# A change to a kernel

A Trainium2 kernel in Tile for eight cores. Each change is traced through the code before it is run; then its result is given, and at the end why.

## The inputs

From the reference program:

~~~python
kernel_name = 'mk_adj_resnorm_d2_adj_r2_0a1044'
~~~

The reference program's inputs, by name, type and shape, before any split over the cores:

~~~text
x: bfloat16 [128, 128, 128]
adj: bfloat16 [128, 128]
L0_gnn_Wg0: bfloat16 [128, 128]
L0_gnn_bg0: bfloat16 [128]
L0_gnn_Wg1: bfloat16 [128, 128]
L0_gnn_bg1: bfloat16 [128]
L0_gnn_Wih: bfloat16 [4, 512, 128]
L0_gnn_Whh: bfloat16 [4, 512, 128]
L0_gnn_bih: bfloat16 [4, 512]
L0_gnn_bhh: bfloat16 [4, 512]
L1_gnn_W: bfloat16 [3, 128, 128]
L1_gnn_bias: bfloat16 [128]
~~~

## The kernel

This version passes the check below.

~~~python
from contextlib import ExitStack
import concourse.bass as bass
import concourse.tile as tile
from concourse import mybir
from concourse.libnrt import (
    TRN2_NUM_CORES_PER_NODE,
    PhysicalAddress,
    get_dma_mask_from_physical,
    logical_to_physical_core_id,
)
from concourse.kernels.custom_comms.operand import DstId, remote_transfer
from concourse.masks import make_identity
BF = mybir.dt.bfloat16
F32 = mybir.dt.float32
ALU = mybir.AluOpType
ACT = mybir.ActivationFunctionType
P = 128
NB = 16
HB = 4
EPS = 1e-5
PE, AC, DV, PO, SP, DM = "PE", "ACT", "DVE", "POOL", "SP", "DMA"
OFF = (11.8, 17.6, 62.9, 38.9)
SOFF = {(1, 3): 30.2, (2, 2): -54.3, (3, 2): -25.0, (3, 4): -20.8, (3, 5): -21.2, (3, 0): 15.1, (2, 3): -18.0, (0, 3): 34.2, (1, 5): 1.2, (2, 0): 94.1, (2, 5): 11.1, (2, 1): -28.2, (2, 4): -13.8, (3, 1): 73.0, (0, 4): 12.0, (0, 5): -1.6, (0, 1): 67.2, (1, 2): 0.8, (0, 2): 60.0, (1, 1): 15.7, (3, 3): -48.3, (1, 4): 15.7, (1, 0): 20.7, (0, 0): -19.1}
PTR = {1: (), 2: (), 3: ()}
MODE = {(0, 1): 0, (0, 2): 0, (0, 3): 0, (1, 1): 0, (1, 2): 0, (1, 3): 0}
PEN = -0.12
PARTS = (2, 2, 2, 1)
COLD = 5.0
FILL = 0.6
ARMS = 512
LAT = {PE: 0.20, AC: 0.14, DV: 0.13, PO: 0.14, SP: 0.0, DM: 1.15}
class Bank:
    def __init__(self, kind="bank"):
        self.kind = kind
        self.readers = 0
        self.idx = None
        self.done = []
class Op:
    def __init__(self, impl, deps, alloc, free, off, name, at):
        self.impl, self.deps, self.alloc, self.free, self.off, self.name, self.at = impl, deps, alloc, free, off, name, at
        self.succ = []
        self.bl = 0.0
        self.end = None
        self.start = 0.0
        self.eng = None
class Sched:
    def __init__(self, pools):
        self.ops = []
        self.pools = pools
        self.off = None
    def add(self, impl, deps=(), alloc=(), free=(), name="", at=0.0, off=None):
        deps = [d for d in deps if d is not None]
        o = Op(impl, deps, alloc, free, self.off if off is None else off, name, at)
        for d in deps:
            d.succ.append(o)
        for b in free:
            b.readers += 1
        self.ops.append(o)
        return o
    def solve(self, off):
        for o in self.ops:
            o.end = None
            o.rdy = o.at
            for b in o.alloc:
                b.idx, b.done = None, []
        for o in reversed(self.ops):
            dur = min(v[0] for v in o.impl.values())
            o.bl = dur + max([0.15 + s.bl for s in o.succ], default=0.0)
        for o in self.ops:
            o.pr = o.bl + off(o.off)
        free_at = {e: 0.0 for e in (PE, AC, DV, PO, SP, DM)}
        banks = {k: [0.0] * n for k, n in self.pools.items()}
        wait = {o: len(o.deps) for o in self.ops}
        pend = [o for o in self.ops if not o.deps]
        INF = float("inf")
        order = []
        while pend:
            avail = {k: sorted(b for b in v if b is not None) for k, v in banks.items()}
            best, first = {}, {}
            for o in pend:
                t0 = o.rdy
                if o.alloc:
                    av = avail[o.alloc[0].kind]
                    if len(av) < len(o.alloc):
                        continue
                    t0 = max(t0, av[len(o.alloc) - 1])
                end = INF
                for e, (dur, _) in o.impl.items():
                    te = max(t0, free_at[e])
                    fe = te + dur + (PEN if e == AC else 0.0)
                    if fe < end:
                        end, t, e_ = fe, te, e
                best.setdefault(e_, []).append((t, o))
                first[e_] = min(first.get(e_, INF), t)
            e = min(first, key=first.get)
            t, o = max(((t, o) for t, o in best[e] if t <= first[e] + 0.03), key=lambda v: v[1].pr)
            o.eng, o.start, o.end = e, t, t + o.impl[e][0] * (2.0 if e == PE and t < COLD else 1.0)
            free_at[e] = o.end
            for b in o.alloc:
                b.idx = min((v, i) for i, v in enumerate(banks[b.kind]) if v is not None)[1]
                banks[b.kind][b.idx] = None
            for b in o.free:
                b.done.append(o.end + LAT[e])
                if len(b.done) == b.readers:
                    banks[b.kind][b.idx] = max(b.done)
            pend.remove(o)
            for n in o.succ:
                wait[n] -= 1
                n.rdy = max(n.rdy, o.end + (0.0 if e == PE and PE in n.impl else LAT[e]))
                if not wait[n]:
                    pend.append(n)
            order.append(o)
        assert len(order) == len(self.ops)
        order.sort(key=lambda o: o.start)
        return order
    @staticmethod
    def fill(order, fn):
        res, work, busy = [], [], 0.75
        for o in order:
            if o.eng == PE:
                while o.start - busy > 0.13:
                    d = 0.11 * (2.0 if busy < COLD else 1.0)
                    if busy >= COLD:
                        used = sum(max(0.0, e - max(s, busy - 3.4)) for s, e in work)
                        if used > FILL * 3.4:
                            busy += 0.05
                            continue
                    x = Op({PE: (d, fn)}, (), (), (), 0.0, "fill", 0.0)
                    x.eng, x.start, x.end = PE, busy, busy + d
                    res.append(x)
                    work.append((x.start, x.end))
                    busy += d
                busy = max(busy, o.end)
                work.append((o.start, o.end))
            res.append(o)
        return res
def mm(n, cols):
    return n * (0.513e-3 * cols + 0.003)
def act(cols, ps=True, ptr=False):
    return 0.833e-3 * cols + (0.05 if ps else 0.093) + (0.093 if ptr else 0)
def dvp(cols):
    return 1.04e-3 * cols + 0.066
def dvb(cols):
    return 0.52e-3 * cols + 0.068
def pol(cols):
    return 1.75e-3 * cols + 0.1
def input_shard_spec():
    return {"x": (("core_a", "core_b", "hbm"), None, None)}
def kernel(tc, ins, outs):
    nc = tc.nc
    out = outs[0]
    NH = NB // HB
    NP = NB // 2
    S = Sched({"bank": 7, "big": 36, "S": 10, "sm": 12, "W": 12})
    V, G, A_, T = nc.vector, nc.gpsimd, nc.scalar, nc.tensor
    with ExitStack() as es:
        cst = es.enter_context(tc.tile_pool(name="cst", bufs=1))
        pp = es.enter_context(tc.tile_pool(name="pp", bufs=1, space=bass.MemoryType.PSUM))
        psum = [pp.tile([P, 512], F32, name=f"bank{i}") for i in range(8)]
        def pb(b, *shape, dt=F32):
            ap = psum[b.idx][:]
            if dt != F32:
                ap = ap.bitcast(dt)
            n = 1
            for v in shape:
                n *= v
            ap = ap[:, 0:n]
            if len(shape) == 2:
                ap = ap.rearrange("p (a b) -> p a b", b=shape[1])
            return ap
        def ct(shape, name, dt=BF):
            return cst.tile(shape, dt, name=name)
        work = {k: [ct([P, n], f"{k}{i}") for i in range(S.pools[k])] for k, n in (("big", 512), ("S", 768), ("sm", 256), ("W", 1024))}
        es.enter_context(tc.manual_schedule())
        every = [ct([P, 8, 2 * P], f"every{h}") for h in range(NP)]
        adj_sb = ct([P, P], "adj_sb")
        x_sb = [ct([P, HB, P], f"x{h}") for h in range(NH)]
        wg0, wg1 = ct([P, P], "wg0"), ct([P, P], "wg1")
        bg0, bg1 = ct([P, P], "bg0"), ct([P, P], "bg1")
        brow = ct([P, 4, P], "brow")
        w1, b1 = ct([P, 3, P], "w1"), ct([P, P], "b1")
        wst = {}
        ld = {}
        clock = [1.3]
        def load(eng, key, dst, src, dur):
            eng.dma_start(out=dst, in_=src)
            clock[0] += dur
            ld[key] = S.add({SP: (0.0, None)}, at=clock[0] + 1.0, name=f"ld{key}")
        def xsrc(h):
            return ins["x"][h * HB:(h + 1) * HB].rearrange("b t f -> t b f")
        def wload(eng, nm, p):
            t = ct([P, 4, P], f"st{nm}{p}")
            load(eng, (nm, p), t[:], ins["L0_gnn_" + nm][p].rearrange("(g r) f -> r g f", r=P), 0.73)
            wst[nm, p] = t
        warm = ct([P, 512], "warm")
        V.memset(warm[:], 0.0)
        wa = ct([P, 1], "wa")
        ident = ct([P, P], "ident")
        make_identity(nc, ident[:])
        V.memset(bg0[:], 0.0)
        V.memset(brow[:], 0.0)
        load(nc.sync, "adj", adj_sb[:], ins["adj"][:, :], 0.19)
        load(nc.scalar, ("x", 0), x_sb[0][:], xsrc(0), 0.75)
        load(nc.sync, ("x", 1), x_sb[1][:], xsrc(1), 0.73)
        load(nc.scalar, "wg0", wg0[:], ins["L0_gnn_Wg0"][:, :], 0.19)
        A_.activation(wa[:], warm[:, 0:1], ACT.Sigmoid)
        load(nc.sync, "wg1", wg1[:], ins["L0_gnn_Wg1"][:, :], 0.19)
        load(nc.gpsimd, "bg0", bg0[0:2, :], ins["L0_gnn_bg0"][:].partition_broadcast(2), 0.0)
        load(nc.gpsimd, "bg1", bg1[:], ins["L0_gnn_bg1"][:].partition_broadcast(P), 0.19)
        wload(nc.sync, "Wih", 0)
        for j, nm in enumerate(("bih", "bhh")):
            load(nc.gpsimd, nm, brow[4 * j:4 * j + 4], ins["L0_gnn_" + nm].rearrange("p (g r) -> g p r", r=P), 0.3)
        load(nc.sync, ("x", 2), x_sb[2][:], xsrc(2), 0.73)
        wload(nc.sync, "Wih", 1)
        wload(nc.sync, "Whh", 1)
        load(nc.sync, ("x", 3), x_sb[3][:], xsrc(3), 0.73)
        for p in (2, 3):
            wload(nc.sync, "Wih", p)
            wload(nc.sync, "Whh", p)
        load(nc.sync, "w1", w1[:], ins["L1_gnn_W"].rearrange("k f o -> f k o"), 0.55)
        load(nc.sync, "b1", b1[:], ins["L1_gnn_bias"][:].partition_broadcast(P), 0.19)
        negp = ct([2, 1], "negp", F32)
        G.iota(negp[:], pattern=[[0, 1]], base=0, channel_multiplier=-1, allow_small_or_imprecise_dtypes=True)
        ones = ct([P, P], "ones")
        V.memset(ones[:], 1.0)
        cc = es.enter_context(tc.collective(
            replica_groups=[list(range(8))], shared_outs=[e[:] for e in every], sems=NP))
        def simple(eng, dur, fn, deps=(), **kw):
            return S.add({eng: (dur, fn)}, deps, **kw)
        def evac(cols, fa, fd, deps, bank, dd=None, name="evac"):
            return S.add({AC: (act(cols), fa), DV: (dvp(cols) if dd is None else dd, fd)}, deps, free=[bank], name=name)
        b = Bank()
        adjT = ct([P, P], "adjT")
        o = simple(PE, 0.11, lambda b=b: T.transpose(pb(b, P, dt=BF), adj_sb[:], ident[:]), [ld["adj"]], alloc=[b],
                   name="adjT", at=2.1)
        o_adjT = evac(P, lambda b=b: A_.copy(adjT[:], pb(b, P, dt=BF)), lambda b=b: V.tensor_copy(adjT[:], pb(b, P, dt=BF)),
                      [o], b, 0.14)
        rs = ct([P, P], "rs")
        rhi = ct([2, P], "rhi")
        G.memset(rs[:], 0.0)
        b = Bank()
        o = simple(PE, 0.1, lambda b=b: T.matmul(pb(b, P)[0:2], lhsT=ones[:, 0:2], rhs=adjT[:], start=True, stop=True),
                   [o_adjT], alloc=[b], name="rs")
        o = simple(DV, 0.2, lambda b=b: V.tensor_copy(rhi[:], pb(b, P)[0:2]), [o], name="rhi")
        o_rs = simple(DV, 0.2, lambda b=b: V.scalar_tensor_tensor(
            out=rs[0:2], in0=rhi[:], scalar=negp[:, 0:1], in1=pb(b, P)[0:2], op0=ALU.mult, op1=ALU.add),
            [o], free=[b], name="rs2")
        sel = ct([P, 4], "sel")
        oh = ct([P, 4, 256], "oh")
        biasT = ct([P, 4, 4], "biasT", F32)
        o_sel = simple(PO, 0.15, lambda: G.tensor_add(sel[:], ident[:, 0:4], ident[:, 4:8]), at=2.5, name="sel")
        o_oh = None
        for k, gate in enumerate((1, 0, 3, 2)):
            o_oh = simple(PO, 0.4, lambda k=k, gate=gate: G.tensor_copy(
                oh[:, k, :], sel[:, gate:gate + 1].to_broadcast([P, 256])), [o_sel, o_oh], name="oh")
        b = Bank()
        def f(b=b):
            for p in range(4):
                T.matmul(pb(b, 4, 4)[:, p, :], lhsT=brow[:, p, :], rhs=sel[:], start=True, stop=True)
        pbias = Bank()
        def f(b=pbias):
            v = pb(b, 4, 4)
            for p in range(4):
                T.matmul(v[:, p, :], lhsT=brow[:, p, :], rhs=sel[:], start=True, stop=True)
        o = simple(PE, 0.1, f, [o_sel, ld["bih"], ld["bhh"]], alloc=[pbias], name="biasT")
        o_bias = simple(DV, 0.1, lambda: V.tensor_copy(biasT[:], pb(pbias, 4, 4)), [o], free=[pbias], name="biasT")
        wT, o_w = {}, {}
        for (nm, p), t in wst.items():
            wt = ct([P, 4, P], f"T{nm}{p}")
            b = Bank()
            def f(b=b, t=t):
                v = pb(b, 4, P, dt=BF)
                for g in range(4):
                    T.transpose(v[:, g, :], t[:, g, :], ident[:])
            o = simple(PE, mm(4, P), f, [ld[nm, p]], alloc=[b], at=2.1, name=f"tr{nm}{p}")
            o_w[nm, p] = evac(512, lambda b=b, wt=wt: A_.copy(wt[:], pb(b, 4, P, dt=BF)),
                              lambda b=b, wt=wt: V.tensor_copy(wt[:], pb(b, 4, P, dt=BF)), [o], b, 0.335, name=f"ev{nm}{p}")
            wT[nm, p] = wt
        xc = [ct([P, HB, P], f"xc{h}") for h in range(NH)]
        o_xc = []
        for h in range(NH):
            src, prev, w = x_sb[h], ld["x", h], P
            while w > 1:
                w //= 2
                dst = ct([P, HB, w], f"sx{h}_{w}", F32)
                prev = simple(PO, 0.18 + 1.75e-3 * HB * w, lambda src=src, dst=dst, w=w: G.tensor_add(
                    dst[:], src[:, :, 0:w], src[:, :, w:2 * w]), [prev], name="sx")
                src = dst
            mx = ct([P, HB], f"mx{h}", F32)
            prev = simple(PO, 0.2, lambda src=src, mx=mx: G.tensor_scalar(
                out=mx[:], in0=src[:, :, 0], scalar1=1.0 / P, scalar2=None, op0=ALU.mult), [prev], name="mx")
            o_xc.append(simple(PO, 1.0, lambda h=h, mx=mx: G.tensor_sub(
                xc[h][:], x_sb[h][:], mx[:].unsqueeze(2).to_broadcast([P, HB, P])), [prev], name="xc"))
        cen = ct([P, P], "cen")
        mhalf = ct([P, 2], "mhalf", F32)
        ez = ct([P, 2, 192], "ez")
        am = ct([P, 3, P], "am")
        ar = ct([P, 3, 2, 64], "ar")
        wc = ct([P, 3, P], "wc")
        b1c = ct([P, P], "b1c")
        one0 = ct([P, P], "one0")
        G.memset(one0[:], 0.0)
        G.memset(one0[0:1, :], 1.0)
        o_late = [simple(PO, 0.05, lambda: G.memset(mhalf[:], -0.5), at=2.5)]
        o_late.append(simple(PO, 0.5, lambda: G.tensor_scalar(out=cen[:], in0=ident[:], scalar1=-1.0 / P, scalar2=None,
                                                              op0=ALU.add), at=2.5))
        o = simple(PO, 0.35, lambda: G.memset(ez[:], 0.0), at=2.5)
        for j in range(2):
            o = simple(PO, 0.18, lambda j=j: G.tensor_copy(ez[:, j, 64:128],
                                                           ident[:].rearrange("p (m j) -> p j m", j=2)[:, j, :]), [o])
        o_late.append(o)
        o_ar = []
        for k, (op, sg_) in enumerate(((ALU.is_equal, 1), (ALU.is_gt, 1), (ALU.is_gt, -1))):
            o = simple(PO, 0.24, lambda k=k, op=op, sg_=sg_: G.affine_select(
                out=am[:, k, :], in_=adjT[:], pattern=[[-sg_, P]], compare_op=op, fill=0.0, base=0,
                channel_multiplier=sg_), [o_adjT])
            o_ar.append(simple(PO, 0.24, lambda k=k: G.tensor_copy(
                ar[:, k], am[:, k, :].rearrange("p (m j) -> p j m", j=2)), [o]))
        ws, wm = ct([P, 3], "ws", F32), ct([P, 3], "wm", F32)
        bs, bm = ct([P, 1], "bs", F32), ct([P, 1], "bm", F32)
        o = simple(DV, 0.47, lambda: V.reduce_sum(ws[:], w1[:], axis=mybir.AxisListType.X), [ld["w1"]])
        o = simple(DV, 0.07, lambda: V.tensor_scalar_mul(wm[:], ws[:], 1.0 / P), [o])
        o_late.append(simple(PO, 0.8, lambda: G.tensor_sub(wc[:], w1[:], wm[:].unsqueeze(2).to_broadcast([P, 3, P])), [o]))
        o = simple(DV, 0.2, lambda: V.reduce_sum(bs[:], b1[:], axis=mybir.AxisListType.X), [ld["b1"]])
        o = simple(DV, 0.07, lambda: V.tensor_scalar_mul(bm[:], bs[:], 1.0 / P), [o])
        o_b1 = simple(PO, 0.4, lambda: G.tensor_sub(b1c[:], b1[:], bm[:].to_broadcast([P, P])), [o])
        H = [ct([P, 2 * HB, P], f"H{g}") for g in range(2)]
        def gnn(hh, parts):
            g, h = divmod(hh, 2)
            xs = x_sb[hh]
            xa, h1, y1 = [ct([P, HB, P], f"{n}{hh}") for n in ("xa", "h1", "y1")]
            nb = HB // parts
            n = nb * P
            res = []
            def v2(t, c):
                return t[:, c * nb:(c + 1) * nb, :]
            for c in range(parts):
                bk = [Bank() for _ in range(4)]
                bb = range(c * nb, (c + 1) * nb)
                def f(bk=bk, bb=bb):
                    for i, b in enumerate(bb):
                        T.matmul(pb(bk[0], nb, P)[:, i, :], lhsT=xs[:, b, :], rhs=adjT[:], start=True, stop=True)
                o = simple(PE, mm(nb, P), f, [ld["x", hh], o_adjT], alloc=[bk[0]], name="xa")
                o = evac(n, lambda bk=bk, c=c: A_.copy(v2(xa, c), pb(bk[0], nb, P)),
                         lambda bk=bk, c=c: V.tensor_copy(v2(xa, c), pb(bk[0], nb, P)), [o], bk[0])
                def f(bk=bk, c=c):
                    T.matmul(pb(bk[1], nb, P), lhsT=wg0[:], rhs=v2(xa, c), start=True, stop=False)
                    T.matmul(pb(bk[1], nb, P), lhsT=bg0[:], rhs=rs[:].unsqueeze(1).to_broadcast([P, nb, P]), start=False, stop=True)
                o = simple(PE, mm(2, n), f, [o, o_rs, ld["wg0"], ld["bg0"]], alloc=[bk[1]], name="h1")
                o = evac(n, lambda bk=bk, c=c: A_.activation(v2(h1, c), pb(bk[1], nb, P), ACT.Relu),
                         lambda bk=bk, c=c: V.tensor_scalar_max(v2(h1, c), pb(bk[1], nb, P), 0.0), [o], bk[1])
                def f(bk=bk, bb=bb):
                    for i, b in enumerate(bb):
                        T.matmul(pb(bk[2], nb, P)[:, i, :], lhsT=h1[:, b, :], rhs=wg1[:], start=True, stop=True)
                o = simple(PE, mm(nb, P), f, [o, ld["wg1"]], alloc=[bk[2]], name="y1")
                o = simple(DV, dvp(n), lambda bk=bk, c=c: V.tensor_add(
                    v2(y1, c), pb(bk[2], nb, P), bg1[:].unsqueeze(1).to_broadcast([P, nb, P])),
                    [o, ld["bg1"]], free=[bk[2]], name="y1")
                def f(bk=bk, bb=bb):
                    for i, b in enumerate(bb):
                        T.matmul(pb(bk[3], nb, P)[:, i, :], lhsT=y1[:, b, :], rhs=adjT[:], start=True, stop=True)
                o = simple(PE, mm(nb, P), f, [o], alloc=[bk[3]], name="H")
                hd = H[g][:, h * HB + c * nb:h * HB + (c + 1) * nb, :]
                res.append(evac(n, lambda bk=bk, hd=hd: A_.activation(hd, pb(bk[3], nb, P), ACT.Relu),
                                lambda bk=bk, hd=hd: V.tensor_scalar_max(hd, pb(bk[3], nb, P), 0.0), [o], bk[3]))
            return res
        class Work(Bank):
            def __call__(self):
                return work[self.kind][self.idx]
        def cell(p, xin, o_x, hprev, o_h, cg, o_c, hout, n, nb, hfree, halloc, o_p=None):
            first = hprev is None
            fi, uv, cn = Work("W"), Work("W"), Work("W")
            so, th = Work("big"), Work("big")
            def two(t):
                return t()[:, 0:2 * n].rearrange("p (k n) -> p k n", n=n)
            dst = {1: lambda: two(fi)[:, 0, :], 0: lambda: two(fi)[:, 1, :], 2: lambda: two(cg)[:, 1, :],
                   3: lambda: so()[:, 0:n]}
            oa, last = {}, None
            for gate in ((0, 2, 3) if first else (1, 0, 2, 3)):
                bk = Bank()
                ga = {1: [fi], 0: [fi] if first else [], 2: [cg] if first else [], 3: [so]}[gate]
                def f1(bk=bk, gate=gate):
                    T.matmul(pb(bk, 512)[:, 0:n], lhsT=wT["Wih", p][:, gate, :], rhs=xin, start=True, stop=first)
                def f2(bk=bk, gate=gate):
                    T.matmul(pb(bk, 512)[:, 0:n], lhsT=wT["Whh", p][:, gate, :], rhs=hprev(), start=False, stop=True)
                def f3(bk=bk, gate=gate):
                    A_.activation(dst[gate](), pb(bk, 512)[:, 0:n], ACT.Tanh if gate == 2 else ACT.Sigmoid,
                                  bias=biasT[:, p, gate:gate + 1])
                o = simple(PE, mm(1, n), f1, [o_w["Wih", p], o_p] + o_x, alloc=[bk], name=f"x{p}")
                if not first:
                    o = simple(PE, mm(1, n), f2, [o, o_w["Whh", p], o_h], free=[hfree], name=f"h{p}")
                oa[gate] = simple(AC, act(n, ptr=True), f3, [o, o_bias] + ([oa[1]] if gate == 0 and not first else []),
                                  alloc=ga, free=[bk], name=f"a{p}{gate}")
            if first:
                oc = simple(DV, dvb(n), lambda: V.tensor_mul(two(cn)[:, 0, :], two(fi)[:, 1, :], two(cg)[:, 1, :]),
                            [oa[0], oa[2]], alloc=[cn], free=[fi, cg], name="c")
            else:
                ou = simple(DV, dvb(2 * n), lambda: V.tensor_mul(two(uv), two(fi), two(cg)), [oa[1], oa[0], oa[2], o_c],
                            alloc=[uv], free=[fi, cg], name="uv")
                oc = simple(DV, dvb(n), lambda: V.tensor_add(two(cn)[:, 0, :], two(uv)[:, 0, :], two(uv)[:, 1, :]), [ou],
                            alloc=[cn], free=[uv], name="c")
            ot = simple(AC, act(n, ps=False), lambda: A_.activation(th()[:, 0:n], two(cn)[:, 0, :], ACT.Tanh), [oc],
                        alloc=[th], free=[cn], name="th")
            oh_ = simple(DV, dvb(n), lambda: V.tensor_mul(
                hout(), so()[:, 0:n].rearrange("p (b w) -> p b w", b=nb),
                th()[:, 0:n].rearrange("p (b w) -> p b w", b=nb)), [ot, oa[3]], alloc=halloc, free=[so, th], name="h")
            return cn, oc, oh_, oa[0]
        def cellm(hh, p, xin, o_x, hprev, o_h, cg, o_c, hout, nw, hfree, halloc, o_p):
            n = HB * nw
            first = hprev is None
            s0 = 1 if first else 0
            split = 4 if 4 * n <= 512 else 3 if 3 * n <= 512 else 2
            bks = [Bank()] if split == 4 else [Bank(), Bank()]
            order = [(k, gate) for k, gate in enumerate((1, 0, 3, 2)) if k >= s0]
            def gv(lo, hi):
                b, o = (0, 0) if hi <= split else (1, split)
                return pb(bks[b], 512)[:, (lo - o) * n:(hi - o) * n].rearrange("p (k n) -> p k n", n=n)
            def f1():
                opened = set()
                def opens(k):
                    b = 0 if k < split else 1
                    new = b not in opened
                    opened.add(b)
                    return new
                for lo, hi in ((s0, split), (split, 4)):
                    hi = min([hi] + [k for k in PTR[p] if k >= lo])
                    if lo < hi:
                        T.matmul(gv(lo, hi), lhsT=brow[:, p, :], rhs=oh[:, lo:hi, 0:n], start=opens(lo), stop=False,
                                 skip_group_check=True)
                for k, gate in order:
                    T.matmul(gv(k, k + 1)[:, 0, :], lhsT=wT["Wih", p][:, gate, :], rhs=xin, start=opens(k), stop=first,
                             skip_group_check=True)
            def f2():
                for k, gate in order:
                    T.matmul(gv(k, k + 1)[:, 0, :], lhsT=wT["Whh", p][:, gate, :], rhs=hprev(), start=False, stop=True,
                             skip_group_check=True)
            o = simple(PE, mm(2 * len(order) - len(PTR[p]), n), f1, [o_w["Wih", p], o_oh, o_p] + o_x, alloc=bks, name=f"X{p}")
            if not first:
                o = simple(PE, mm(4, n), f2, [o, o_w["Whh", p], o_h], free=[hfree], name=f"H{p}")
            s_, cn, th, uv = Work("S"), Work("big"), Work("sm"), Work("big")
            ga = [cg] if first else []
            def sv(lo, hi):
                return s_()[:, lo * n:hi * n].rearrange("p (k n) -> p k n", n=n)
            def cv(t):
                return t()[:, 0:2 * n].rearrange("p (k n) -> p k n", n=n)
            def sig(lo, hi, **kw):
                return simple(AC, act((hi - lo) * n), lambda: A_.activation(sv(lo, hi), gv(lo, hi), ACT.Sigmoid), [o],
                              free=[bks[0 if hi <= split else 1]], name=f"S{p}", **kw)
            if split == 2:
                o1 = sig(s0, 2, alloc=[s_])
                o1b = None
            else:
                o1 = o1b = sig(s0, 3, alloc=[s_])
            def kw(k):
                return {"bias": biasT[:, p, (1, 0, 3, 2)[k]:(1, 0, 3, 2)[k] + 1]} if k in PTR[p] else {}
            o2 = simple(AC, act(n, ptr=3 in PTR[p]), lambda: A_.activation(cv(cg)[:, 1, :], gv(3, 4)[:, 0, :], ACT.Tanh,
                                                                           **kw(3)), [o, o_bias], alloc=ga,
                        free=[bks[-1]], name=f"g{p}")
            if split == 2:
                o1b = S.add({AC: (act(n, ptr=2 in PTR[p]), lambda: A_.activation(
                    sv(2, 3)[:, 0, :], gv(2, 3)[:, 0, :], ACT.Sigmoid, **kw(2)))}, [o, o1, o_bias],
                            free=[bks[1]], name=f"S{p}")
            if first:
                oc = simple(DV, dvb(n), lambda: V.tensor_mul(cv(cn)[:, 0, :], sv(1, 2)[:, 0, :], cv(cg)[:, 1, :]), [o1, o2],
                            alloc=[cn], free=[s_, cg], name="c")
            else:
                o3 = simple(DV, dvb(2 * n), lambda: V.tensor_mul(cv(uv), sv(0, 2), cv(cg)), [o1, o2, o_c],
                            alloc=[uv], free=[s_, cg], name="uv")
                oc = simple(DV, dvb(n), lambda: V.tensor_add(cv(cn)[:, 0, :], cv(uv)[:, 0, :], cv(uv)[:, 1, :]), [o3],
                            alloc=[cn], free=[uv], name="c")
            ot = simple(AC, act(n, ps=False), lambda: A_.activation(th()[:, 0:n], cv(cn)[:, 0, :], ACT.Tanh), [oc],
                        alloc=[th], free=[cn], name="th")
            oh_ = simple(DV, dvb(n), lambda: V.tensor_mul(
                hout(), s_()[:, 2 * n:3 * n].rearrange("p (b w) -> p b w", b=HB),
                th()[:, 0:n].rearrange("p (b w) -> p b w", b=HB)), [ot, o1b], alloc=halloc, free=[s_, th], name="h")
            return cn, oc, oh_, o1
        def lstm1(hh, o):
            hs = H[hh // 2][:, HB * (hh % 2):HB * (hh % 2 + 1), :]
            return cell(0, hs, o, None, None, Work("W"), None, lambda: hs, 512, HB, None, ())[2]
        def lstm(hh, p, o, joint):
            g = hh // 2
            s = p + 1
            nw = P // s
            nb = 2 * HB if joint else HB
            lo = 0 if joint else HB * (hh % 2)
            win = H[g][:, lo:lo + nb, 0:nw * s].rearrange("p b (w s) -> p b w s", s=s)
            hp, oh_, oc, hw, o_p = None, None, None, None, None
            cg = Work("W" if joint else "big")
            for k in range(s):
                if k == s - 1:
                    ho, ht = lambda k=k: win[:, :, :, k], None
                else:
                    ht = Work("big" if joint else "sm")
                    ho = lambda ht=ht: ht()[:, 0:nb * nw].rearrange("p (b w) -> p b w", b=nb)
                if joint:
                    cg, oc, oh_, o_p = cell(p, win[:, :, :, k], o, hp, oh_, cg, oc, ho, nb * nw, nb, hw, [ht] if ht else [], o_p)
                else:
                    cg, oc, oh_, o_p = cellm(hh, p, win[:, :, :, k], o, hp, oh_, cg, oc, ho, nw, hw, [ht] if ht else [], o_p)
                hp, hw = ho, ht
            return oh_
        def rstd(bk, dep, nm):
            stt, mv = ct([P, 2, 6], f"stt{nm}", F32), ct([P, 2, 2], f"mv{nm}", F32)
            ve, r = ct([P, 2], f"ve{nm}", F32), ct([P, 2], f"r{nm}", F32)
            os_ = []
            for b in range(2):
                def fd(b=b):
                    V.bn_stats(out=stt[:, b, :], in_=pb(bk, 2, P)[:, b, :])
                    V.bn_aggr(out=mv[:, b, :], in_=stt[:, b, :])
                def fa(b=b):
                    A_.activation(junk[:, b, :], pb(bk, 2, P)[:, b, :], ACT.Square, scale=float(P) ** -0.5,
                                  accum_out=mv[:, b, 1:2])
                os_.append(S.add({DV: (0.34, fd), AC: (0.25, fa)}, [dep], name="bn"))
            o = simple(DV, 0.07, lambda: V.tensor_scalar(out=ve[:], in0=mv[:, :, 1], scalar1=EPS, scalar2=None, op0=ALU.add),
                       os_, name="ve")
            return r, simple(PO, 0.67, lambda: G.tensor_tensor(out=r[:], in0=ve[:], in1=mhalf[:], op=ALU.pow),
                             [o, o_late[0]], name="pow")
        def scaled(dst, bk, r, deps, nm):
            def fd():
                V.tensor_mul(dst[:], pb(bk, 2, P), r[:].unsqueeze(2).to_broadcast([P, 2, P]))
            def fa():
                for b in range(2):
                    A_.activation(dst[:, b, :], pb(bk, 2, P)[:, b, :], ACT.Copy, scale=r[:, b:b + 1])
            return S.add({DV: (dvp(256), fd), AC: (0.5, fa)}, deps, free=[bk], name=nm)
        junk = ct([P, 2, P], "junk")
        def fin(pi, o_h):
            hh, a = divmod(pi, 2)
            g, h = divmod(hh, 2)
            bs_ = 2 * a
            bk = Bank()
            def f1():
                T.matmul(pb(bk, 256), lhsT=ident[:], rhs=xc[hh][:, bs_:bs_ + 2, :].rearrange("p b f -> p (b f)"),
                         start=True, stop=False, skip_group_check=True)
                for b in range(2):
                    T.matmul(pb(bk, 2, P)[:, b, :], lhsT=H[g][:, h * HB + bs_ + b, :], rhs=cen[:], start=False,
                             stop=(b == 1), skip_group_check=True)
            o = simple(PE, mm(1, 256) + mm(2, 128), f1, [o_h, o_xc[hh]] + o_late[:2], alloc=[bk], name="F1")
            r, o2 = rstd(bk, o, f"a{pi}")
            x1 = ct([P, 2, P], f"xn{pi}")
            o_x1 = scaled(x1, bk, r, [o, o2], "x1")
            q = ct([P, 6, 2, 64], f"q{pi}")
            oq = []
            for b in range(2):
                bq = Bank()
                o = simple(PE, mm(1, 384), lambda b=b, bq=bq: T.matmul(
                    pb(bq, 384), lhsT=x1[:, b, :], rhs=ar[:].rearrange("p k j m -> p (k j m)"), start=True, stop=True),
                    [o_x1] + o_ar, alloc=[bq], name="Q")
                oq.append(evac(384, lambda b=b, bq=bq: A_.copy(q[:, :, b, :], pb(bq, 6, 64)),
                               lambda b=b, bq=bq: V.tensor_copy(q[:, :, b, :], pb(bq, 6, 64)), [o], bq, name="qe"))
            bo = Bank()
            def f2():
                T.matmul(pb(bo, 2, P), lhsT=one0[:], rhs=b1c[:].unsqueeze(1).to_broadcast([P, 2, P]), start=True, stop=False,
                         skip_group_check=True)
                for j in range(2):
                    v = pb(bo, 2, P)[:, j, :]
                    T.matmul(v, lhsT=ez[:, j, 64:192], rhs=x1[:, 0, :], start=False, stop=False, skip_group_check=True)
                    T.matmul(v, lhsT=ez[:, j, 0:128], rhs=x1[:, 1, :], start=False, stop=False, skip_group_check=True)
            def f3():
                for j in range(2):
                    v = pb(bo, 2, P)[:, j, :]
                    for k in range(3):
                        T.matmul(v, lhsT=q[:, 2 * k + j, :, :].rearrange("p b m -> p (b m)"), rhs=wc[:, k, :], start=False,
                                 stop=(k == 2), skip_group_check=True)
            o = simple(PE, mm(1, 256) + mm(4, 128), f2, [o_x1, o_b1] + o_late, alloc=[bo], name="R")
            o = simple(PE, mm(6, 128), f3, [o] + oq, name="O")
            r2, o2 = rstd(bo, o, f"b{pi}")
            ob = ct([P, 2, P], f"ob{pi}")
            o = scaled(ob, bo, r2, [o, o2], "ob")
            def f4():
                for arm in tc.SwitchCoreId([mybir.EngineType.Pool, mybir.EngineType.SP], n=ARMS):
                    rank = arm.logical % 8
                    dst = logical_to_physical_core_id(arm.logical - rank, arm.node_id_4, trn_type="TRN2")
                    src = int(arm) % TRN2_NUM_CORES_PER_NODE
                    mask = get_dma_mask_from_physical(src, dst)
                    pa = PhysicalAddress.from_phys(dst)
                    cc.remote_dma_fused([remote_transfer(
                        dst_ids=[DstId(rid=arm.pa.rid, pnc=pa.pnc)], dma_engine_mask=mask,
                        remote_sem=cc.sems[pi].sem, src=ob[:].rearrange("p b f -> p (b f)"), dst=every[pi][:, rank, :])])
                    if rank == 0:
                        peers = [logical_to_physical_core_id(arm.logical + r, arm.node_id_4, trn_type="TRN2")
                                 for r in range(8)]
                        total = sum(get_dma_mask_from_physical(c, dst).bit_count() for c in peers)
                        cc.wait_inc(cc.sems[pi], total, acquire=[every[pi][:]])
                        to = out.rearrange("(r n b) (m j) f -> n (b m) r (j f)", r=8, b=2, j=2)[pi]
                        nc.sync.dma_start(out=to, in_=every[pi][:])
            o = simple(PO, 0.87, f4, [o], name="send")
            o = simple(DM, 0.15, None, [o], name="bc")
            return simple(DM, 1.46, None, [o], name="st")
        def off(hh, stage, d=0.0):
            S.off = (hh, stage, d)
        for g in range(2):
            os_ = {}
            for hh in (2 * g, 2 * g + 1):
                off(hh, 0)
                o = gnn(hh, PARTS[hh])
                off(hh, 1)
                os_[hh] = [lstm1(hh, o)]
            for p in (1, 2, 3):
                if MODE[g, p]:
                    off(2 * g, p + 1)
                    o = [lstm(2 * g, p, sum(os_.values(), []), True)]
                    os_ = {hh: o for hh in os_}
                else:
                    for hh in os_:
                        off(hh, p + 1)
                        os_[hh] = [lstm(hh, p, os_[hh], False)]
            for hh in os_:
                for a in range(2):
                    off(hh, 5, -0.5 * a)
                    fin(2 * hh + a, os_[hh][0])
        order = S.fill(S.solve(lambda k: 0.0 if k is None else OFF[k[0]] + SOFF.get(k[:2], 0.0) + k[2]), lambda: T.matmul(psum[7][:, 0:256], lhsT=warm[:, 0:P], rhs=warm[:, 0:256], start=True,
                                                   stop=True))
        for o in order:
            fn = o.impl[o.eng][1]
            if fn is not None:
                fn()
~~~

## The check

Each version is built for the chip and then run in the instruction-level simulator with its race detector on. The run must end, and the outputs must be finite and agree with the reference within bounds. A version can fail by a data race, a semaphore race, a deadlock, NaN or inf, wrong values, a read of memory that it has not written, or a refusal by the build. The simulator fills memory that was never written with NaN and refuses most reads of bytes that still belong to an earlier tile. Tile gives a tile its slot at its first write; tiles of one tag take their slots in the order in which the code first writes them, while other ready work may be reordered; a deadlock over slots is found when the kernel is built.

## Change 1, to the kernel above

~~~diff
--- before.py
+++ after.py
@@ -510,10 +510,8 @@
                     A_.activation(junk[:, b, :], pb(bk, 2, P)[:, b, :], ACT.Square, scale=float(P) ** -0.5,
                                   accum_out=mv[:, b, 1:2])
                 os_.append(S.add({DV: (0.34, fd), AC: (0.25, fa)}, [dep], name="bn"))
-            o = simple(DV, 0.07, lambda: V.tensor_scalar(out=ve[:], in0=mv[:, :, 1], scalar1=EPS, scalar2=None, op0=ALU.add),
-                       os_, name="ve")
-            return r, simple(PO, 0.67, lambda: G.tensor_tensor(out=r[:], in0=ve[:], in1=mhalf[:], op=ALU.pow),
-                             [o, o_late[0]], name="pow")
+            return r, simple(PO, 0.67, lambda: G.tensor_scalar(out=r[:], in0=mv[:, :, 1], scalar1=EPS, scalar2=-0.5,
+                                                               op0=ALU.add, op1=ALU.pow), os_, name="pow")
         def scaled(dst, bk, r, deps, nm):
             def fd():
                 V.tensor_mul(dst[:], pb(bk, 2, P), r[:].unsqueeze(2).to_broadcast([P, 2, P]))
~~~

### Trace

1. The diff has one hunk, in `rstd`. It drops the DVE op `ve` (add EPS into `ve`) and the Pool op `tensor_tensor(... in0=ve, in1=mhalf, op=ALU.pow)`. In their place goes one Pool `tensor_scalar` that reads `mv[:, :, 1]`, applies `add` with 1e-5 and then `pow` with -0.5, and writes `r`. Its dependencies are `os_` alone; the edges from `ve` and `o_late[0]` disappear. No PSUM bank, pool tag or semaphore is named. `ve` is still declared but has no accessor in `rstd`.

2. Do the values agree? Old: ve = var + 1e-5, then ve to the power in `mhalf`, which `G.memset(mhalf[:], -0.5)` fills. New: (var + 1e-5) to the power -0.5, with op0 applied before op1. For var = 0 the base is 1e-5, giving about 316, which is finite. `mv`, `ve`, `r` and `mhalf` are all F32, so no rounding to bf16 is gained or lost. The result is the same number.

3. Who writes `mv[:, :, 1]` before the read? For b = 0 and b = 1, `fd` runs `V.bn_aggr(out=mv[:, b, :], ...)`, filling mean and variance, or `fa` runs the Square with `accum_out=mv[:, b, 1:2]`. Scale 128^-0.5 squared is 1/128, so the sum is the mean square; the data are centred by `cen` and `xc`, or by `wc` and `b1c`. Both b are in `os_`, so both columns are written earlier in the emitted order. Column 0 may stay unwritten on the ACT path; does the new read touch it? The slice `[:, :, 1]` gives offsets 1 and 3 of four floats, never 0 or 2. No unwritten byte is read.

4. Could the removed DVE op have carried a wait that now goes missing? Before, DVE waited for ACT or itself, and Pool waited for DVE. Now Pool reads bytes that DVE or ACT wrote directly. The kernel contains no handwritten semaphore here; dependencies come from the accesses to `mv`, and the operand is named in the instruction itself. `manual_schedule` fixes the order, and the emission loop calls `fn()` by `o.start`; Pool starts at least 0.13 or 0.14 after a producer's end, so writer precedes reader. The tracked read-after-write on `mv` supplies the wait.

5. Is the new operand legal on Pool? `mv` and `r` are SBUF tiles from `ct`, so the rule in the Trainium skill's GPSIMD page that this engine has no PSUM access is respected. Input shape is [128, 2] with a step of two floats, output [128, 2]. Pool `tensor_scalar` with immediates and a strided fp32 input is present in `mx` (`src[:, :, 0]`), and `ALU.pow` on Pool was in the removed line. The combination of add and pow in one instruction is new; the Trainium skill does not say that Pool refuses it. No printed line refuses it.

6. Does dropping `o_late[0]` expose anything? It guarded only `mhalf`, which the new instruction does not read. `R` still takes all of `o_late`, and `F1` takes `o_late[:2]`, so those indices keep their meaning. `mhalf` is merely written and unused; `ve` takes no more than before, so space does not grow.

7. Can the list scheduler stall on the altered graph? There are 8 `fin` calls with two `rstd` each, so 16 `ve` ops vanish; no `alloc` or `free` changes. For `fin(0)`: `F1` holds one bank until `x1`, then each `Q` takes one until `qe`, and `R` takes `bo` until `ob`. The middle one, `fin(4)`, and the last, `fin(7)`, repeat it. Bank counts per op are unaltered against 7; priorities fall by about 0.22 upstream and starts move earlier by about 0.2. Nothing in this small shift points at a stall, though the whole solve cannot be run by hand.

8. Sends: `f4` uses `cc.sems[pi]` and `every[pi]`, one for each of 8 `pi`. A reorder of sends would be common to all cores, since the order is computed from constants. No `cc.sems[pi]` is shared between the sends of two different `pi`.

9. Weighing: no fault was found. The riskiest access is Pool's direct read of `mv[:, :, 1]` across engines, closed by `os_` in the dependency list and the tracked operand. A build refusal of the fused add/pow or a stalled solve remains a small residue. The forecast is a pass.

Verdict before the run: it passes the check (chance of passing: 83 in 100).

### Result

The version was refused by the build.

~~~text
AssertionError: tensor_scalar on nc.gpsimd: op0=add and op1=pow must each be one of bypass, add, subtract, mult, max, min, is_equal, is_gt, is_ge, is_le, is_lt, the Pool engine's TENSOR_SCALAR op set (neuron-cc: NCC_IXCG966 "Instruction engine check failed (Pool)"; a bit-vector op pair is a Vector-engine-only form there, NCC_IBIR766). not_equal and the bit-vector ops run on nc.vector.tensor_scalar; divide, pow, mod and abs_max on neither engine's tensor_scalar
~~~

## Trying a fix

The message refuses a `tensor_scalar` on `nc.gpsimd` with op0=add and op1=pow: `add` is in the Pool set for that instruction, `pow` is not, and the message says that the vector engine's `tensor_scalar` lacks it too. Only the new line in `rstd`, with `op0=ALU.add, op1=ALU.pow`, has that pair. The old line raised `ve` to the power in `mhalf` by `tensor_tensor`, a form that passed. The other Pool `tensor_scalar` calls, for `mx` and `cen`, use `mult` and `add`. This repair supplies the power through `tensor_tensor` again while the addition stays off DVE. Both instructions fit in one Pool op of the schedule: the first writes `ve`, the second reads `ve` and `mhalf`. Its dependency list names the memset of `mhalf`, `o_late[0]`, again.

~~~diff
--- before.py
+++ after.py
@@ -511,6 +511,8 @@
                                   accum_out=mv[:, b, 1:2])
                 os_.append(S.add({DV: (0.34, fd), AC: (0.25, fa)}, [dep], name="bn"))
-            return r, simple(PO, 0.67, lambda: G.tensor_scalar(out=r[:], in0=mv[:, :, 1], scalar1=EPS, scalar2=-0.5,
-                                                               op0=ALU.add, op1=ALU.pow), os_, name="pow")
+            def fp():
+                G.tensor_scalar(out=ve[:], in0=mv[:, :, 1], scalar1=EPS, scalar2=None, op0=ALU.add)
+                G.tensor_tensor(out=r[:], in0=ve[:], in1=mhalf[:], op=ALU.pow)
+            return r, simple(PO, 0.67, fp, os_ + [o_late[0]], name="pow")
         def scaled(dst, bk, r, deps, nm):
             def fd():
~~~

Pool's `tensor_scalar` now has only `add`, which the message permits, and the `tensor_tensor` with `pow` is the accepted line. The refusal came from a lambda that runs after `solve`, so the altered graph had already been scheduled. The `o_late[0]` edge adds nothing to that order, because `F1` already waits for it. Each `ve` is private to its `rstd` call and is written in full before the read. A fault hidden behind the refusal is the remaining risk, and it is small. Chance of passing: 93 in 100.

The patched version passed the check.

The run confirms that an `add` on Pool followed by the `tensor_tensor` power builds and gives accepted values; the patched version was not run on a chip. The patch cures the fault for the check and keeps the addition off DVE. It gives up the single fused instruction and still needs `ve` and `mhalf`. The schedule's estimate of 0.67 now covers two Pool instructions. The run does not show the `o_late[0]` edge to be needed.

## Why change 1 failed

An ALU op is legal only within the op set of the instruction that carries it, and the builder tests both ops of a Pool `tensor_scalar` when that instruction is built. The rule comes from the message. Before the change, the power went through `tensor_tensor` with the exponent in `mhalf`. The `pow` op has only a `PO` implementation, so whatever order the solver gives, the emission loop reaches the refused call.

On a chip. The build refuses this version, so no program exists and nothing reaches a chip.

The trace in hindsight. Step 5 went wrong. It argued that Pool `tensor_scalar` stands in `mx`, that "`ALU.pow` on Pool was in the removed line", and that "No printed line refuses it". The first uses only `mult`; the second is a `tensor_tensor`. The input in `mx` is not strided either: its `src` is then [P, HB, 1], so `src[:, :, 0]` steps by one float. Legality was carried from one instruction to another, and the absence of a refusal was taken as permission.

The printed code gave a hint: every other Pool `tensor_scalar` uses `mult` or `add`, while the one power is a `tensor_tensor` with a tile `mhalf` kept just to hold -0.5. That suggests the rule without proving it.

Step 9 named a refusal of the add/pow pair as residue, yet ranked the cross-engine read of `mv` as riskier. The patched version still makes that read from Pool and passes, which bears out steps 3 and 4 on it. The count of 16 `ve` ops in step 7 is right, but its figure for the priorities is too small: each removed `ve` takes 0.07 + 0.15 = 0.22 from the path, and an op upstream of both `rstd` calls of a `fin`, such as `F1`, loses about 0.44. Its shift of the starts, about 0.2, likewise counts one `rstd`: two on one path give up to about 0.4. The refusal does not turn on either figure.

To carry over. When a change moves an ALU op into another instruction on the same engine, check that op against that instruction's own op set: on Pool, `pow` builds in `tensor_tensor` here and is refused in `tensor_scalar`.
